# A change to a kernel

A Trainium2 kernel in raw Bass. Each change is traced through the code before it is run; then its result is given, and at the end why.

## The inputs

From the reference program:

~~~python
kernel_name = 'mk_sandwich_d1_jaxref_r4_e6cff5'
~~~

The reference program's inputs, by name, type and shape:

~~~text
L0_attn_x: float32 [8, 2048, 256]
L0_attn_Wk: float32 [256, 256]
L0_attn_Wq: float32 [256, 256]
L0_attn_Wv: float32 [256, 256]
L0_attn_Wo: float32 [256, 256]
L0_attn_bo: float32 [256]
L0_ffn_W_r: float32 [256, 256]
L0_ffn_W_k: float32 [256, 256]
L0_ffn_W_v: float32 [256, 256]
L0_ffn_mu_r: float32 [256]
L0_ffn_mu_k: float32 [256]
~~~

## The kernel

This version passes the check below. Parts that the changes do not touch are left out, as marked.

~~~python
from contextlib import ExitStack
import concourse.bass as bass
from concourse import mybir
F32 = mybir.dt.float32
F16 = mybir.dt.float16
ALU = mybir.AluOpType
ACT = mybir.ActivationFunctionType
AX = mybir.AxisListType
P = 128
HALF = P // 2
def sandwich(nc, x, Wk, Wq, Wv, Wo, bo, W_r, W_k, W_v, mu_r, mu_k, out):
    B, L, A = x.shape
    H, HS, M, ITERS = 16, 16, 64, 6
    KB = A // P
    HB = H // KB
    PAIRS, PB = H // 2, H // 2 // KB
    CH = 512
    NC, NT = L // CH, CH // P
    DEN = L // M
    TM = P // DEN
    EPS = 1e-5
    QSCALE = HS ** -0.5
    assert HS * HB == P and M == HALF and NC == 4 and NT == 4
    ctx = ExitStack()
    with ctx:
        def sb(name, shape, dt=F32, c=ctx):
            return c.enter_context(nc.sbuf_tensor(name, shape, dt))
        def sem(name):
            return ctx.enter_context(nc.semaphore(name))
        bank = [ctx.enter_context(nc.psum_tensor(f"bank{i}", [P, 512], F32)) for i in range(2)]
        wide = [ctx.enter_context(nc.psum_tensor(f"wide{i}", [P, 1024], F32)) for i in range(2)]
        acc = [ctx.enter_context(nc.psum_tensor(f"acc{i}", [P, 512], F32)) for i in range(2)]
        lm_dram = nc.dram_tensor("landmarks", [B, P, 4 * KB * M], F16).ap()
        zt_dram = nc.dram_tensor("inverse", [B, P, PAIRS * M], F32).ap()
        ident = sb("ident", [P, P])
        pool_w = sb("pool_w", [P, 2 * M - TM])
        head_mask = sb("head_mask", [P, HB])
        ones_pair = sb("ones_pair", [P, 2 * HS])
        ones32 = sb("ones32", [P, 32])
# ... lines 40 to 48 stand in the diff
        wo = sb("wo", [P, KB, A])
        wrT = sb("wrT", [P, KB, A])
        wkT = sb("wkT", [P, KB, A])
        wvT = sb("wvT", [P, KB, A])
        bo_all = sb("bo_all", [P, A])
# ... lines 54 to 56 left out
        eyes_made = sem("eyes_made")
        wT_full = sem("wT_full")
        wT_drained = sem("wT_drained")
        NCONST = 17
        NW = 7 + 1 + 2
        part1 = ctx.enter_context(ExitStack())
        GR = 4
# ... lines 64 to 70 stand in the diff
        rstd1 = [sb(f"rstd1{s}", [P, NTL], c=part1) for s in ROWS]
        pw = [sb(f"pw{s}", [P, NTL * (M + TM)], c=part1) for s in ROWS]
        stl = [sb(f"stl{s}", [M, 6], c=part1) for s in ROWS]
        mvl = [sb(f"mvl{s}", [M, 2], c=part1) for s in ROWS]
        xl = [sb(f"xl{s}", [M, A], c=part1) for s in ROWS]
        xlT = [sb(f"xlT{s}", [P, KB, M], c=part1) for s in ROWS]
        qlT = [sb(f"qlT{s}", [P, 2, KB, M], c=part1) for s in ROWS]
        lm16 = [sb(f"lm16{s}", [P, 4, KB, M], F16, c=part1) for s in ROWS]
        qbd = [sb(f"qbd{s}", [P, KB, HB, M], c=part1) for s in ROWS]
        X = [sb(f"X{s}", [P, PAIRS, M], c=part1) for s in ROWS]
        XT = [sb(f"XT{s}", [P, PAIRS, M], c=part1) for s in ROWS]
        mx = [sb(f"mx{s}", [P, PAIRS], c=part1) for s in ROWS]
        rsum1 = [sb(f"rsum1{s}", [P, PAIRS], c=part1) for s in ROWS]
        rcp1 = [sb(f"rcp1{s}", [P, PAIRS], c=part1) for s in ROWS]
        rc1 = [sb(f"rc1{s}", [P, 2, PAIRS], c=part1) for s in ROWS]
        cm = [sb(f"cm{s}", [PAIRS, 2, 2], c=part1) for s in ROWS]
# ... lines 87 to 118 stand in the diff
        block = ctx.enter_context(nc.Block())
        part1.close()
        xin = [sb(f"xin{i}", [P, NT, A], c=part2) for i in range(2)]
        xhat = [sb(f"xhat{i}", [P, NT, A], c=part2) for i in range(2)]
        xT = sb("xT", [P, KB, CH], c=part2)
        qh = sb("qh", [P, KB, L], F16, c=part2)
        ql = sb("ql", [P, KB, L], F16, c=part2)
        kh = sb("kh", [P, KB, L], F16, c=part2)
        kl = sb("kl", [P, KB, L], F16, c=part2)
# ... lines 128 to 130 left out
        nmax = sb("nmax", [P, KB, PB, P], F16, c=part2)
        m1 = sb("m1", [P, L // P, H], c=part2)
        m1T = sb("m1T", [P, CH], F16, c=part2)
        q_bd = sb("q_bd", [P, 2, KB, HB, M], F16, c=part2)
        kA_bd = sb("kA_bd", [P, 1, KB, HB, M], F16, c=part2)
# ... lines 136 to 157 left out
        held = {e: sem(f"held_{n}") for e, n in ((nc.sync.engine, "sp"), (nc.vector.engine, "dve"), (nc.gpsimd.engine, "pool"), (nc.tensor.engine, "pe"))}
        def hold(eng):
            eng.sem_inc(held[eng.engine], 1)
        class Norm:
# ... lines 162 to 184 left out
            def root(self, act, g, c):
# ... lines 186 to 190 left out
                nc.scalar.activation(self.rstd[c % self.copies][:, :], self.ln[:, :], ACT.Exp,
                                     scale=-0.5).then_inc(self.rstd_made, 1)
# ... lines 193 to 278 left out
        def part2_program(eng, stage):
# ... lines 280 to 291 left out
            for key in LAST:
                if key[0] in stage:
                    stage[key[0]](at, B - 1, key[1])
# ... lines 295 to 297 left out
        def _(sp):
            for w, (dst, src) in enumerate([(wq, Wq), (wk, Wk), (wv, Wv), (wo, Wo)]):
                sp.dma_start(dst[:, :, :], src.rearrange("(k p) n -> p k n", p=P)).then_inc(weights_in, 16)
            for w, src in enumerate([W_r, W_k, W_v]):
                sp.dma_start(wnat[:, w, :, :], src.rearrange("(k p) n -> p k n", p=P)).then_inc(weights_in, 16)
            sp.dma_start(bo_all[:, :], bo.rearrange("(a n) -> a n", a=1).to_broadcast([P, A])).then_inc(weights_in, 16)
            for w, src in enumerate([mu_r, mu_k]):
                sp.dma_start(mu[:, w, :], src.rearrange("(k p) -> p k", p=P),
                             allow_slow_non_contiguous=True).then_inc(weights_in, 16)
# ... lines 307 to 315 stand in the diff
                    sp.wait_ge(p_dve, of(dve_steps, i, "lmlo", s))
                    hold(sp)
                    sp.dma_start(lm_dram[bass.ds(n, 1)].rearrange("a p n -> p (a n)"),
# ... lines 319 to 328 stand in the diff
            sp.wait_ge(setup2, 6)
            def load_bd(dst, lo, key, b, done):
                n = 2 if lo else 1
                src = lm_dram[bass.ds(b, 1)].rearrange("a p (t w k m) -> p (a t) w k m", t=2, w=2, k=KB)
                for h in range(HB):
                    r = slice(h * HS, (h + 1) * HS)
                    for t in range(n):
                        sp.dma_start(dst[r, t, :, h, :], src[r, t, key, :, :]).then_inc(done, 16)
            def stage_X(at, b, c):
                if c == 0:
                    if not isinstance(b, int):
                        sp.wait_ge(m3_max, b)
                        hold(sp)
# ... lines 342 to 344 left out
                if not (isinstance(b, int) and c < 2):
                    sp.wait_ge(norm_x.applied, b * NC + c - 1)
                    hold(sp)
                src = x[bass.ds(b, 1), c * CH:(c + 1) * CH, :].rearrange("a (t p) n -> p (a t) n", p=P)
                sp.dma_start(xin[c % 2][:, :, :], src).then_inc(x_in[c % 2], 16)
            def stage_F(at, b, c):
                if c:
                    return
                if not isinstance(b, int):
                    sp.wait_ge(k_bd_free, b)
                    sp.wait_ge(zt_free, b)
                    hold(sp)
                load_bd(kE_bd, True, 1, b, kE_bd_in)
                sp.dma_start(zt[:, :, :].rearrange("p a m -> p (a m)"),
                             zt_dram[bass.ds(b, 1)].rearrange("a p n -> p (a n)")).then_inc(zt_in, 16)
            def stage_W(at, b, c):
                if not isinstance(b, int):
                    sp.wait_ge(q_bd_free, b + 1)
                    hold(sp)
                    load_bd(q_bd, True, 0, b + 1, q_bd_in)
            def stage_E(at, b, c):
                sp.wait_ge(xm_made, older(b, c))
                hold(sp)
                src = x[bass.ds(b, 1), c * CH:(c + 1) * CH, :].rearrange("a (t p) n -> p (a t) n", p=P)
                sp.dma_start(xres[c % 2][:, :, :], src).then_inc(res_in[c % 2], 16)
            def stage_GA(at, b, c):
                sp.wait_ge(fin_made, b * NC + c + 1)
                hold(sp)
                dst = out[bass.ds(b, 1), c * CH:(c + 1) * CH, :].rearrange("a (t p) n -> p (a t) n", p=P)
                sp.dma_start(dst, ob[c % 2][:, :, :]).then_inc(fin_out[c % 2], 16)
            part2_program(sp, {"X": stage_X, "F": stage_F, "W": stage_W, "E": stage_E, "GA": stage_GA})
            for i in range(2):
                sp.wait_ge(fin_out[i], 16 * B * NC // 2)
        @block.gpsimd
        def _(pool):
            g = nc.gpsimd
            g.memset(ident[:, :], 0.0).then_inc(const_made, 1)
            g.memset(pool_w[:, :], 1.0 / DEN).then_inc(const_made, 1)
# ... lines 383 to 390 left out
            g.affine_select(out=pool_w[:, :], in_=pool_w[:, :], compare_op=ALU.is_ge, fill=0.0, base=DEN * o,
                            pattern=[[-DEN, 2 * M - TM]], channel_multiplier=1).then_inc(const_made, 1)
# ... lines 393 to 407 left out
            ns = neg_sel[:, :, :].rearrange("k p (j m) -> k p j m", j=2)
            g.affine_select(out=ns, in_=ns, compare_op=ALU.not_equal, fill=-1.0, base=0,
                            pattern=[[-2, PAIRS], [-1, 2], [0, M]], channel_multiplier=1).then_inc(const_made, 1)
            g.memset(ones4[:, :], 0.0).then_inc(const_made, 1)
            pool.wait_ge(const_made, 15)
# ... lines 413 to 418 stand in the diff
            pool.wait_ge(zt_out, 16 * B)
            g.memset(q_bd[:, :, :, :, :], 0.0).then_inc(setup2, 1)
            g.memset(kA_bd[:, :, :, :, :], 0.0).then_inc(setup2, 1)
            g.memset(kE_bd[:, :, :, :, :], 0.0).then_inc(setup2, 1)
            g.memset(wbd[:, :, :, :], 0.0).then_inc(setup2, 1)
            g.memset(nmax[:, :, :, :], 0.0).then_inc(setup2, 1)
            g.memset(m1T[:, :], 0.0).then_inc(setup2, 1)
            def stage_OA(at, b, c):
# ... lines 427 to 430 left out
                g.tensor_tensor(xm[c % 3][:, :, :], yy[:, :, :], xres[c % 2][:, :, :],
                                ALU.add).then_inc(xm_made, 1)
            def stage_GA(at, b, c):
                pool.wait_ge(norm_f.applied, b * NC + c + 1)
                g.tensor_tensor(ob[c % 2][:, :, :], ob[c % 2][:, :, :], xm[c % 3][:, :, :],
                                ALU.add).then_inc(fin_made, 1)
            part2_program(pool, {"OA": stage_OA, "GA": stage_GA})
        @block.scalar
        def _(act):
            sc = nc.scalar
            nc.scalar.preload_act_table_set("natural_log_exp_and_others")
            for w, dst in enumerate([wrT, wkT, wvT]):
# ... lines 443 to 448 stand in the diff
                    sc.activation(ln1[s][:, :], mv1[s][:, :, 1], ACT.Ln, bias=EPS).then_inc(p_act, 1)
                    act.wait_ge(p_act, of(act_steps, i, "ln", s))
                    sc.activation(rstd1[s][:, :], ln1[s][:, :], ACT.Exp, scale=-0.5).then_inc(p_act, 1)
                for s in ROWS:
                    act.wait_ge(p_pe, of(pe_steps, i, "lT", s))
                    sc.activation(xlT[s][:, :, :], pb[s][1][:, 0:KB * M].rearrange("p (k m) -> p k m", k=KB),
                                  ACT.Copy).then_inc(p_act, 1)
                for s in ROWS:
                    act.wait_ge(p_pe, of(pe_steps, i, "qk", s))
                    qk = pb[s][0][:, 0:2 * KB * M].rearrange("p (a k m) -> p a k m", a=2, k=KB)
                    sc.activation(qlT[s][:, 0, :, :], qk[:, 0, :, :], ACT.Copy, scale=QSCALE).then_inc(p_act, 1)
                    sc.activation(qlT[s][:, 1, :, :], qk[:, 1, :, :], ACT.Copy).then_inc(p_act, 1)
                    act.wait_ge(p_act, of(act_steps, i, "kl", s))
                    act.wait_ge(lm_out, 16 * GR * i)
                    sc.activation(lm16[s][:, 0:2, :, :], qlT[s][:, :, :, :], ACT.Copy).then_inc(p_act, 1)
                for s in ROWS:
                    act.wait_ge(p_dve, of(dve_steps, i, "shift", s))
# ... lines 466 to 483 stand in the diff
            act.wait_ge(zt_out, 16 * B)
            def stage_X(at, b, c):
                if not (isinstance(b, int) and c < 2):
                    act.wait_ge(norm_x.applied, b * NC + c - 1)
                norm_x.root(act, b * NC + c, c)
            def stage_R(at, b, c):
                u, a = at["R", c].bank, at["R", c].acc
                for k in range(KB):
                    act.wait_ge(bank_full[k], u + 1)
                    sc.activation(xT[:, k, :], bank[k][:, :], ACT.Copy).then_inc(bank_drained[k], 1)
            def stage_A(at, b, c):
                u, a = at["A", c].bank, at["A", c].acc
                span = slice(c * CH, (c + 1) * CH)
                for k in range(KB):
                    act.wait_ge(bank_full[k], u + 1)
                    sc.activation(qh[:, k, span], bank[k][:, :], ACT.Copy, scale=QSCALE).then_inc(q_hi, 1)
                for k in range(KB):
                    act.wait_ge(acc_full[k], a + 1)
                    sc.activation(kh[:, k, span], acc[k][:, :], ACT.Copy).then_inc(k_hi, 1)
            def stage_F(at, b, c):
                u = at["F", 0].wide
                for t in range(c * NT, (c + 1) * NT):
# ... lines 506 to 508 left out
                    sc.activation(e3[t % 2][:, :], wide[t % 2][:, :], ACT.Exp).then_inc(wide_drained[t % 2], 1)
            def stage_W(at, b, c):
                a = at["W", 0].acc
                act.wait_ge(acc_full[0], a + 1)
                sc.activation(uT[:, :], acc[0][:, 0:KB * P], ACT.Copy).then_inc(acc_drained[0], 1)
                act.wait_ge(acc_full[1], a + 1)
                sc.activation(rs3[:, :], acc[1][:, 0:256], ACT.Copy).then_inc(acc_drained[1], 1)
            def stage_V(at, b, c):
                u = at["V", 0].bank
                for j in range(2):
# ... lines 519 to 521 left out
                    sc.activation(wbd[r, :, j, :], bank[j][r, 0:PAIRS * HS].rearrange("p (a d) -> p a d", a=PAIRS),
                                  ACT.Copy).then_inc(bank_drained[j], 1)
            def stage_D(at, b, c):
                u = at["D", c]
                for j in range(2):
                    act.wait_ge(bank_full[j], u.bank + 1)
                    sc.activation(m1T[0:H, j * 256:(j + 1) * 256], bank[j][0:H, 0:256],
                                  ACT.Copy).then_inc(bank_drained[j], 1)
# ... lines 530 to 535 left out
            def stage_H(at, b, c):
                u, n = at["H", c].bank, b * NC + c
                for k in range(KB):
                    act.wait_ge(bank_full[k], u + 1)
                    act.wait_ge(acc_drained[k], at["H", c].acc)
                    sc.activation(rc[:, k, :], bank[k][:, :], ACT.Ln).then_inc(bank_drained[k], 1)
                    act.wait_ge(bank_drained[k], u + 1)
                    sc.activation(rc[:, k, :], rc[:, k, :], ACT.Exp, scale=-1.0).then_inc(rc_made, 1)
# ... lines 544 to 548 left out
            def stage_T(at, b, c):
# ... lines 550 to 552 left out
                for k in range(KB):
                    act.wait_ge(bank_full[k], u + 1)
                    sc.activation(x2T[c % 2][:, k, 1:CH + 1], bank[k][:, :], ACT.Copy).then_inc(bank_drained[k], 1)
            def stage_G1(at, b, c):
                u, n = at["G1", c].bank, b * NC + c
                act.wait_ge(norm_f.stats_made, n)
                for j in range(2):
                    act.wait_ge(bank_full[j], u + 1)
                    sc.activation(sg[:, 2 * j:2 * j + 2, :], bank[j][:, :].rearrange("p (t n) -> p t n", t=2),
                                  ACT.Exp, scale=-1.0).then_inc(bank_drained[j], 1)
                for k in range(KB):
                    act.wait_ge(bank_full[k], u + 2)
                    sc.activation(ka[:, k, :], bank[k][:, :], ACT.Relu).then_inc(bank_drained[k], 1)
                for k in range(KB):
                    act.wait_ge(bank_drained[k], u + 2)
                ins = sc.activation(ka[:, :, :], ka[:, :, :], ACT.Square)
# ... lines 569 to 571 left out
                sc.activation(sg[:, :, :], sg[:, :, :], ACT.Ln, bias=1.0).then_inc(sg_ln, 1)
                act.wait_ge(sg_ln, n + 1)
                sc.activation(sg[:, :, :], sg[:, :, :], ACT.Exp, scale=-1.0).then_inc(sg_made, 1)
            def stage_G2(at, b, c):
                n = b * NC + c
                act.wait_ge(norm_f.applied, n)
                norm_f.root(act, n, c)
            part2_program(act, {"X": stage_X, "R": stage_R, "A": stage_A, "V": stage_V, "D": stage_D, "F": stage_F, "W": stage_W, "E": stage_E, "H": stage_H, "O": stage_O, "N": stage_N, "T": stage_T, "G1": stage_G1,
                                "G2": stage_G2})
        @block.vector
# ... lines 582 to 603 stand in the diff
                    for t in range(NTL):
                        ins = v.bn_aggr(mv1[s][:, t, :], st1[s][:, t, :])
                    ins.then_inc(p_dve, 1)
                for s in ROWS:
                    dve.wait_ge(p_act, of(act_steps, i, "rstd", s))
                    v.tensor_tensor(pw[s][:, :].rearrange("p (t c) -> p t c", t=NTL)[:, :, 0:TM],
                                    pool_w[:, M - TM:M].unsqueeze(1).to_broadcast([P, NTL, TM]),
# ... lines 611 to 617 stand in the diff
                    v.bn_aggr(mvl[s][:, :], stl[s][:, :]).then_inc(p_dve, 1)
                    done("mvl", s)
                    v.tensor_scalar(xl[s][:, :], pb[s][0][0:M, 0:A], mvl[s][:, 0:1], None,
                                    ALU.subtract).then_inc(p_dve, 1)
                for s in ROWS:
                    dve.wait_ge(p_act, of(act_steps, i, "lm", s))
                    v.tensor_tensor(lm16[s][:, 2:4, :, :], qlT[s][:, :, :, :], lm16[s][:, 0:2, :, :],
                                    ALU.subtract).then_inc(p_dve, 1)
                    for k in range(KB):
                        ins = v.tensor_tensor(qbd[s][:, k, :, :],
                                              qlT[s][:, 0, k, :].unsqueeze(1).to_broadcast([P, HB, M]),
                                              head_mask[:, :].unsqueeze(2).to_broadcast([P, HB, M]), ALU.mult)
# ... lines 630 to 635 stand in the diff
                                    ALU.subtract).then_inc(p_dve, 1)
                for s in ROWS:
                    dve.wait_ge(p_act, of(act_steps, i, "exp", s))
                    v.tensor_reduce(rsum1[s][:, :], X[s][:, :, :], AX.X, ALU.add).then_inc(p_dve, 1)
                    done("sum", s)
                    v.reciprocal(rcp1[s][:, :], rsum1[s][:, :]).then_inc(p_dve, 1)
                    done("rcp", s)
                    v.tensor_tensor(X[s][:, :, :], X[s][:, :, :], rcp1[s][:, :].unsqueeze(2).to_broadcast(full),
# ... lines 644 to 652 stand in the diff
                                    .rearrange("p (a h m) -> p a h m", a=2, h=2), AX.X, ALU.max).then_inc(p_dve, 1)
                    done("cm", s)
                    v.tensor_tensor(cg[s][:, 0, :], cm[s][:, 0, :], cm[s][:, 1, :], ALU.mult).then_inc(p_dve, 1)
                    done("cg", s)
                    v.reciprocal(cg[s][:, 1, :], cg[s][:, 0, :]).then_inc(p_dve, 1)
                    done("cr", s)
                    v.tensor_copy(gb[s][:, :, :], cg[s][:, 1, :].unsqueeze(2).to_broadcast([PAIRS, 2, M]))\
                        .then_inc(p_dve, 1)
                for s in ROWS:
                    dve.wait_ge(p_pe, of(pe_steps, i, "g", s))
# ... lines 663 to 689 stand in the diff
            dve.wait_ge(zt_out, 16 * B)
            def stage_X(at, b, c):
                dve.wait_ge(x_in[c % 2], 16 * (b * 2 + c // 2 + 1))
                norm_x.stats(dve, xin[c % 2], b * NC + c, c)
            def stage_XA(at, b, c):
# ... lines 695 to 697 left out
            def stage_A(at, b, c):
                u, n = at["A", c], b * NC + c
                span = slice(c * CH, (c + 1) * CH)
                for k in range(KB):
                    dve.wait_ge(q_hi, n * KB + k + 1)
                    v.scalar_tensor_tensor(out=ql[:, k, span], in0=bank[k][:, :], scalar=QSCALE, in1=qh[:, k, span],
                                           op0=ALU.mult, op1=ALU.subtract).then_inc(bank_drained[k], 1)
                for k in range(KB):
                    dve.wait_ge(k_hi, n * KB + k + 1)
                    v.tensor_tensor(kl[:, k, span], acc[k][:, :], kh[:, k, span],
                                    ALU.subtract).then_inc(acc_drained[k], 1)
# ... lines 709 to 712 left out
            def row_maxima(at, b, c, half):
                u = at[f"B{half + 1}", c]
                for j in (2 * half, 2 * half + 1):
                    dve.wait_ge(wide_full[j % 2], u.wide + 1)
                    v.tensor_reduce(m3[:, 2 * j:2 * j + 2, c], wide[j % 2][:, :].rearrange("p (a n) -> p a n", a=2),
                                    AX.X, ALU.max).then_inc(wide_drained[j % 2], 1)
            def token_maxima(at, b, c, half):
                u = at[f"C{half + 1}", c]
                for t in (2 * half, 2 * half + 1):
                    dve.wait_ge(wide_full[t % 2], u.wide + 1)
                    v.tensor_reduce(m1[:, c * NT + t, :], wide[t % 2][:, :].rearrange("p (h m) -> p h m", h=H),
                                    AX.X, ALU.max).then_inc(wide_drained[t % 2], 1)
            def stage_M(at, b, c):
                u = at["M", 0]
                dve.wait_ge(wide_drained[1], u.wide)
                v.tensor_reduce(m3m[:, :], m3[:, :, :], AX.X, ALU.max).then_inc(m3_max, 1)
                for k in range(KB):
                    dve.wait_ge(bank_full[k], u.bank + 1)
                    v.scalar_tensor_tensor(out=nmax[0:PB, k, :, :],
                                           in0=bank[k][0:PB, 0:P].unsqueeze(1).to_broadcast([PB, PB, P]), scalar=-1.0,
                                           in1=ident[0:PB, 0:PB].unsqueeze(2).to_broadcast([PB, PB, P]),
                                           op0=ALU.mult, op1=ALU.mult).then_inc(bank_drained[k], 1)
# ... lines 735 to 746 left out
            def stage_H(at, b, c):
                a, n = at["H", c].acc, b * NC + c
                for k in range(KB):
                    dve.wait_ge(acc_full[k], a + 1)
                    dve.wait_ge(rc_made, n * KB + k + 1)
                    v.tensor_tensor(oT[:, k, :], acc[k][:, :], rc[:, k, :], ALU.mult).then_inc(acc_drained[k], 1)
# ... lines 753 to 772 left out
            def stage_T(at, b, c):
# ... lines 774 to 783 left out
                v.tensor_tensor(dx[:, :, :], cur, prev, ALU.subtract).then_inc(dx_made, 1)
# ... lines 785 to 790 left out
            def stage_G2(at, b, c):
# ... lines 792 to 794 left out
                for j in range(2):
                    dve.wait_ge(bank_full[j], u + 1)
                    v.tensor_tensor(ob[c % 2][:, 2 * j:2 * j + 2, :], bank[j][:, :].rearrange("p (t n) -> p t n", t=2),
                                    sg[:, 2 * j:2 * j + 2, :], ALU.mult).then_inc(bank_drained[j], 1)
# ... lines 799 to 809 left out
        def _(pe):
            mm = nc.tensor.matmul
# ... lines 812 to 814 left out
            for w in range(3):
                if w >= 2:
                    pe.wait_ge(wT_drained, w - 1)
                for k in range(KB):
                    for o in range(KB):
                        ins = tr(wide[w % 2][:, k * A + o * P:k * A + (o + 1) * P],
                                 wnat[:, w, o, k * P:(k + 1) * P], ident[:, :])
                ins.then_inc(wT_full, 1)
            pe.wait_ge(wT_drained, 3)
            def heads(dst, left, right, sem_value=None):
                for a in range(PAIRS):
                    for j in range(2):
# ... lines 827 to 839 stand in the diff
                    for k in range(KB):
                        ins = tr(pb[s][1][:, k * M:(k + 1) * M], xl[s][:, k * P:(k + 1) * P], ident[0:M, 0:M])
                    ins.then_inc(p_pe, 1)
                for s in ROWS:
                    pe.wait_ge(p_act, of(act_steps, i, "xlT", s))
                    for a, w in enumerate((wq, wk)):
                        for o in range(KB):
                            for k in range(KB):
                                ins = mm(pb[s][0][:, (a * KB + o) * M:(a * KB + o + 1) * M],
                                         w[:, k, o * P:(o + 1) * P], xlT[s][:, k, :], start=(k == 0), stop=(k == KB - 1))
                    ins.then_inc(p_pe, 1)
                for s in ROWS:
                    pe.wait_ge(p_dve, of(dve_steps, i, "qbd", s))
                    for a in range(PAIRS):
                        k, j = a // PB, a % PB
                        ins = mm(pb[s][1][:, a * M:(a + 1) * M],
                                 qbd[s][:, k, 2 * j:2 * j + 2, :].rearrange("p h m -> p (h m)"), qlT[s][:, 1, k, :],
                                 start=True, stop=True)
                    ins.then_inc(p_pe, 1)
                for s in ROWS:
                    pe.wait_ge(p_dve, of(dve_steps, i, "X", s))
                    hold(pe)
                    heads(pb[s][0], X[s], lambda r, a: ident[r, r]).then_inc(p_pe, 1)
                for s in ROWS:
                    pe.wait_ge(p_dve, of(dve_steps, i, "cs", s))
                    for a in range(2):
                        ins = tr(pb[s][1][0:PAIRS, a * P:(a + 1) * P], rc1[s][:, a, :], ident[:, :])
                    ins.then_inc(p_pe, 1)
                for s in ROWS:
# ... lines 869 to 899 stand in the diff
                u, n = at["R", c], b * NC + c
                pe.wait_ge(norm_x.applied, n + 1)
                for k in range(KB):
                    pe.wait_ge(bank_drained[k], u.bank)
                    for t in range(NT):
                        ins = tr(bank[k][:, t * P:(t + 1) * P], xhat[c % 2][:, t, k * P:(k + 1) * P], ident[:, :])
                    ins.then_inc(bank_full[k], 1)
            def stage_A(at, b, c):
# ... lines 908 to 910 left out
                for w, dst, drained, n, full in ((wq, bank, bank_drained, u.bank, bank_full),
                                                 (wk, acc, acc_drained, u.acc, acc_full)):
                    for o in range(KB):
# ... lines 914 to 919 left out
                        ins.then_inc(full[o], 1)
# ... lines 921 to 956 left out
            def stage_M(at, b, c):
# ... lines 958 to 963 left out
                for k in range(KB):
                    tr(bank[k][0:PB, 0:P], m3m[:, k * PB:(k + 1) * PB], ident[:, :]).then_inc(bank_full[k], 1)
            def stage_F(at, b, c):
                u = at["F", 0]
                NTL = NC * NT
                def sums(t):
# ... lines 970 to 988 left out
                for t in range(c * NT, (c + 1) * NT):
                    pe.wait_ge(wide_drained[t % 2], u.wide + t // 2)
                    tok = slice(t * P, (t + 1) * P)
                    for k in range(KB):
                        dst = wide[t % 2][:, k * 512:(k + 1) * 512]
# ... lines 994 to 1037 left out
            def stage_E(at, b, c):
# ... lines 1039 to 1044 left out
                for j in range(PAIRS // 2):
                    pe.wait_ge(wide_drained[j % 2], u.wide + j // 2)
                    for i2 in range(2):
                        a = 2 * j + i2
                        k, q = a // PB, a % PB
                        dst = wide[j % 2][:, i2 * CH:(i2 + 1) * CH]
# ... lines 1051 to 1079 left out
            def stage_O(at, b, c):
# ... lines 1081 to 1083 left out
                for j in range(2):
                    pe.wait_ge(bank_drained[j], u)
                    for t in range(2):
                        dst = bank[j][:, t * A:(t + 1) * A]
# ... lines 1088 to 1152 left out
~~~

## The check

Each version is built for the chip and then run in the instruction-level simulator with its race detector on. The run must end, and the outputs must be finite and agree with the reference within bounds. A version can fail by a data race, a semaphore race, a deadlock, NaN or inf, wrong values, a read of memory that it has not written, or a refusal by the build. The simulator fills memory that was never written with NaN and refuses most reads of bytes that still belong to an earlier tile.

## Change 1, to the kernel above

~~~diff
--- before.py
+++ after.py
@@ -40,9 +40,10 @@
         ones4 = sb("ones4", [P, P], F16)
         neg_sel = sb("neg_sel", [P, PAIRS, P], F16)
         eye = sb("eye", [P, M])
-        eye7 = sb("eye7", [P, M])
-        eye15 = sb("eye15", [P, M])
-        eye13 = sb("eye13", [P, M])
+        ident16 = sb("ident16", [P, P], F16)
+        eye7 = sb("eye7", [P, M], F16)
+        eye15 = sb("eye15", [P, M], F16)
+        eye13 = sb("eye13", [P, M], F16)
         wq = sb("wq", [P, KB, A])
         wk = sb("wk", [P, KB, A])
         wv = sb("wv", [P, KB, A])
@@ -64,7 +65,7 @@
         ROWS = range(GR)
         NTL = NC * NT
         wnat = sb("wnat", [P, 3, KB, A], c=part1)
-        x1in = [sb(f"x1in{s}", [P, NTL, A], c=part1) for s in ROWS]
+        x1in = [sb(f"x1in{i}", [P, NTL, A], c=part1) for i in range(2)]
         st1 = [sb(f"st1{s}", [P, NTL, 6], c=part1) for s in ROWS]
         mv1 = [sb(f"mv1{s}", [P, NTL, 2], c=part1) for s in ROWS]
         ln1 = [sb(f"ln1{s}", [P, NTL], c=part1) for s in ROWS]
@@ -87,32 +88,41 @@
         cg = [sb(f"cg{s}", [PAIRS, 2, 2], c=part1) for s in ROWS]
         gb = [sb(f"gb{s}", [PAIRS, 2, M], c=part1) for s in ROWS]
         gcol = [sb(f"gcol{s}", [P, PAIRS], c=part1) for s in ROWS]
-        Z = [sb(f"Z{s}", [P, PAIRS, M], c=part1) for s in ROWS]
-        ZT = [sb(f"ZT{s}", [P, PAIRS, M], c=part1) for s in ROWS]
-        SS = [sb(f"SS{s}", [P, PAIRS, M], c=part1) for s in ROWS]
-        T1 = [sb(f"T1{s}", [P, PAIRS, M], c=part1) for s in ROWS]
-        T2 = [sb(f"T2{s}", [P, PAIRS, M], c=part1) for s in ROWS]
-        T3 = [sb(f"T3{s}", [P, PAIRS, M], c=part1) for s in ROWS]
+        XS, ZS, SS = 64.0, 16.0, 16.0
+        XT_bd = [sb(f"XT_bd{s}", [P, PAIRS, 2, P], F16, c=part1) for s in ROWS]
+        ST_d = [sb(f"ST_d{s}", [P, PAIRS, 2, M], F16, c=part1) for s in ROWS]
+        ST_bd = [sb(f"ST_bd{s}", [P, PAIRS, 2, P], F16, c=part1) for s in ROWS]
+        Z_d = [sb(f"Z_d{s}", [P, PAIRS, 2, M], F16, c=part1) for s in ROWS]
+        ZT_d = [sb(f"ZT_d{s}", [P, PAIRS, 2, M], F16, c=part1) for s in ROWS]
+        ZT_bd = [sb(f"ZT_bd{s}", [P, PAIRS, 2, P], F16, c=part1) for s in ROWS]
         pb = [[bank[0][:, :], bank[1][:, :]], [wide[0][:, 0:512], wide[0][:, 512:1024]],
               [wide[1][:, 0:512], wide[1][:, 512:1024]], [acc[0][:, :], acc[1][:, :]]]
         p_in = [sem(f"p_in{s}") for s in ROWS]
+        p_pooled = sem("p_pooled")
+        p_zero = sem("p_zero")
         p_pe = sem("p_pe")
         p_act = sem("p_act")
         p_dve = sem("p_dve")
         lm_out = sem("lm_out")
         zt_out = sem("zt_out")
-        pe_steps = ([(n, s) for n in ("pooled", "lT", "qk", "logits", "XT", "sums", "g") for s in ROWS]
-                    + [(n, i, s) for i in range(ITERS) for names in (["S"], ["ST1"], ["ST2"], ["Z", "ZT"])
+        pe_steps = ([(n, s) for n in ("lT", "qk", "logits", "XT", "sums", "g") for s in ROWS]
+                    + [(n, i, s) for i in range(ITERS) for names in (["S"], ["T2"], ["T3"], ["Z", "ZT"])
                        for s in ROWS for n in names if not (n == "Z" and i == ITERS - 1)])
-        act_steps = ([(n, s) for names in (["ln", "rstd"], ["xlT"], ["ql", "kl", "lm"], ["exp"], ["XT"])
+        act_steps = ([(n, s) for names in (["ln", "rstd"], ["xlT"], ["ql", "kl", "lm"], ["exp"], ["XT", "XThi"],
+                                           ["Zhi", "ZThi"])
                       for s in ROWS for n in names]
-                     + [(n, i, s) for i in range(ITERS) for n in ("S", "Z") for s in ROWS
-                        if not (n == "Z" and i == ITERS - 1)])
+                     + [(n, i, s) for i in range(ITERS) for names in (["S"], ["ZTbd"], ["T2"], ["T3"], ["Z", "ZT"])
+                        for s in ROWS for n in names
+                        if not (n in ("Z", "ZT", "ZTbd") and i == ITERS - 1)])
         dve_steps = ([(n, s) for names in (["st", "mv"], ["pw"], ["stl", "mvl", "xl"], ["lmlo", "qbd"],
-                                           ["max", "shift"], ["sum", "rcp", "X", "rs"], ["cs"],
-                                           ["cm", "cg", "cr", "gb"], ["gcol", "ZT", "Z"])
+                                           ["max", "shift"], ["sum", "rcp", "X", "rs"], ["cs", "XTlo", "XTbd"],
+                                           ["cm", "cg", "cr", "gb"], ["gcol", "gX", "gXT"], ["Zlo", "ZTlo"])
                       for s in ROWS for n in names]
-                     + [(n, i, s) for i in range(ITERS) for n in ("T1", "T2", "T3", "ZT") for s in ROWS])
+                     + [(n, i, s) for i in range(ITERS)
+                        for names in (["Slo", "Sbd"], ["T2lo"], ["T3lo", "T3bd"], ["Zlo", "ZTlo"])
+                        for s in ROWS for n in names if not (n == "Zlo" and i == ITERS - 1)])
+        def pm(t):
+            return t.rearrange("p (a m) -> p a m", a=PAIRS)
         def of(steps, i, *key):
             return i * len(steps) + steps.index(key) + 1
         part2 = ctx.enter_context(ExitStack())
@@ -307,9 +317,9 @@
             with sp.Fori(0, B // GR) as i:
                 for s in ROWS:
                     n = i * GR + s
-                    sp.wait_ge(p_pe, of(pe_steps, i, "pooled", s) - of(pe_steps, 0, "pooled", s))
+                    sp.wait_ge(p_pooled, i * GR + max(s - 1, 0))
                     hold(sp)
-                    sp.dma_start(x1in[s][:, :, :], x[bass.ds(n, 1)].rearrange("a (t p) n -> p (a t) n", p=P))\
+                    sp.dma_start(x1in[s % 2][:, :, :], x[bass.ds(n, 1)].rearrange("a (t p) n -> p (a t) n", p=P))\
                         .then_inc(p_in[s], 16)
                 for s in ROWS:
                     n = i * GR + s
@@ -319,10 +329,10 @@
                                  lm16[s][:, :, :, :].rearrange("p a k m -> p (a k m)")).then_inc(lm_out, 16)
                 for s in ROWS:
                     n = i * GR + s
-                    sp.wait_ge(p_dve, of(dve_steps, i, "ZT", ITERS - 1, s))
+                    sp.wait_ge(p_dve, of(dve_steps, i, "ZTlo", ITERS - 1, s))
                     hold(sp)
                     sp.dma_start(zt_dram[bass.ds(n, 1)].rearrange("a p n -> p (a n)"),
-                                 ZT[s][:, :, :].rearrange("p a m -> p (a m)")).then_inc(zt_out, 16)
+                                 X[s][:, :, :].rearrange("p a m -> p (a m)")).then_inc(zt_out, 16)
             sp.wait_ge(lm_out, 16 * B)
             sp.wait_ge(zt_out, 16 * B)
             sp.wait_ge(p_pe, len(pe_steps) * B // GR)
@@ -413,6 +423,9 @@
             g.memset(ones4[0:PB, :], 1.0).then_inc(const_made, 1)
             pool.wait_ge(const_made, 7)
             g.tensor_tensor(eye[:, :], ident[:, 0:M], ident[:, M:P], ALU.add).then_inc(const_made, 1)
+            for s in ROWS:
+                for t in (XT_bd, ST_bd, ZT_bd):
+                    g.memset(t[s][:, :, :, :], 0.0).then_inc(p_zero, 1)
             pool.wait_ge(p_pe, len(pe_steps) * B // GR)
             pool.wait_ge(p_dve, len(dve_steps) * B // GR)
             pool.wait_ge(lm_out, 16 * B)
@@ -443,6 +456,7 @@
                 act.wait_ge(wT_full, w + 1)
                 sc.activation(dst[:, :, :], wide[w % 2][:, 0:KB * A].rearrange("p (k n) -> p k n", k=KB),
                               ACT.Copy).then_inc(wT_drained, 1)
+            act.wait_ge(p_zero, 3 * GR)
             with act.Fori(0, B // GR) as i:
                 for s in ROWS:
                     act.wait_ge(p_dve, of(dve_steps, i, "mv", s))
@@ -466,18 +480,37 @@
                     sc.activation(X[s][:, :, :], X[s][:, :, :], ACT.Exp).then_inc(p_act, 1)
                 for s in ROWS:
                     act.wait_ge(p_pe, of(pe_steps, i, "XT", s))
-                    sc.activation(XT[s][:, :, :], pb[s][0].rearrange("p (a m) -> p a m", a=PAIRS),
-                                  ACT.Copy).then_inc(p_act, 1)
+                    sc.activation(XT[s][:, :, :], pm(pb[s][0]), ACT.Copy).then_inc(p_act, 1)
+                    act.wait_ge(p_act, of(act_steps, i, "XT", s))
+                    sc.activation(ST_d[s][:, :, 0, :], XT[s][:, :, :], ACT.Copy, scale=XS).then_inc(p_act, 1)
+                for s in ROWS:
+                    act.wait_ge(p_dve, of(dve_steps, i, "gXT", s))
+                    sc.activation(Z_d[s][:, :, 0, :], XT[s][:, :, :], ACT.Copy, scale=ZS).then_inc(p_act, 1)
+                    sc.activation(ZT_d[s][:, :, 0, :], X[s][:, :, :], ACT.Copy, scale=ZS).then_inc(p_act, 1)
+                def high(name, it, s, dst, src, scale):
+                    act.wait_ge(p_pe, of(pe_steps, i, name, it, s))
+                    sc.activation(dst[s][:, :, 0, :], pm(src), ACT.Copy, scale=scale).then_inc(p_act, 1)
                 for it in range(ITERS):
                     for s in ROWS:
-                        act.wait_ge(p_pe, of(pe_steps, i, "S", it, s))
-                        sc.activation(SS[s][:, :, :], pb[s][0].rearrange("p (a m) -> p a m", a=PAIRS),
-                                      ACT.Copy).then_inc(p_act, 1)
+                        high("S", it, s, ST_d, pb[s][0], SS / (XS * ZS))
                     if it < ITERS - 1:
                         for s in ROWS:
-                            act.wait_ge(p_pe, of(pe_steps, i, "Z", it, s))
-                            sc.activation(Z[s][:, :, :], pb[s][1].rearrange("p (a m) -> p a m", a=PAIRS),
-                                          ACT.Copy, scale=0.25).then_inc(p_act, 1)
+                            if it == 0:
+                                act.wait_ge(p_dve, of(dve_steps, i, "ZTlo", s))
+                            else:
+                                act.wait_ge(p_dve, of(dve_steps, i, "ZTlo", it - 1, s))
+                            for j in range(2):
+                                r = slice(j * HALF, (j + 1) * HALF)
+                                ins = sc.activation(ZT_bd[s][r, :, :, j * M:(j + 1) * M], ZT_d[s][r, :, :, :], ACT.Copy)
+                            ins.then_inc(p_act, 1)
+                    for s in ROWS:
+                        high("T2", it, s, ST_d, pb[s][1], -1.0 / SS)
+                    for s in ROWS:
+                        high("T3", it, s, ST_d, pb[s][0], 1.0 / SS)
+                    if it < ITERS - 1:
+                        for s in ROWS:
+                            high("Z", it, s, Z_d, pb[s][1], 0.25 / SS)
+                            high("ZT", it, s, ZT_d, pb[s][0], 0.25 / SS)
             act.wait_ge(p_pe, len(pe_steps) * B // GR)
             act.wait_ge(p_dve, len(dve_steps) * B // GR)
             act.wait_ge(lm_out, 16 * B)
@@ -582,22 +615,22 @@
         def _(dve):
             v = nc.vector
             dve.wait_ge(const_made, NCONST)
-            for dst, scale in ((eye7, 7.0), (eye15, 15.0), (eye13, 13.0)):
+            v.tensor_copy(ident16[:, :], ident[:, :]).then_inc(eyes_made, 1)
+            for dst, scale in ((eye7, -7.0 * SS), (eye15, 15.0 * SS * SS), (eye13, 13.0 * SS * SS)):
                 v.tensor_scalar(dst[:, :], eye[:, :], scale, None, ALU.mult).then_inc(eyes_made, 1)
-            dve.wait_ge(eyes_made, 3)
+            dve.wait_ge(eyes_made, 4)
             full = [P, PAIRS, M]
-            def pm(t):
-                return t.rearrange("p (a m) -> p a m", a=PAIRS)
             for s in ROWS:
                 v.memset(pw[s][:, :], 0.0).then_inc(eyes_made, 1)
-            dve.wait_ge(eyes_made, 3 + GR)
+            dve.wait_ge(eyes_made, 4 + GR)
+            dve.wait_ge(p_zero, 3 * GR)
             with dve.Fori(0, B // GR) as i:
                 def done(*k):
                     dve.wait_ge(p_dve, of(dve_steps, i, *k))
                 for s in ROWS:
                     dve.wait_ge(p_in[s], 16 * (i + 1))
                     for t in range(NTL):
-                        ins = v.bn_stats(st1[s][:, t, :], x1in[s][:, t, :])
+                        ins = v.bn_stats(st1[s][:, t, :], x1in[s % 2][:, t, :])
                     ins.then_inc(p_dve, 1)
                     done("st", s)
                     hold(dve)
@@ -611,7 +644,7 @@
                                     rstd1[s][:, :].unsqueeze(2).to_broadcast([P, NTL, TM]),
                                     ALU.mult).then_inc(p_dve, 1)
                 for s in ROWS:
-                    dve.wait_ge(p_pe, of(pe_steps, i, "pooled", s))
+                    dve.wait_ge(p_pooled, i * GR + s + 1)
                     v.bn_stats(stl[s][:, :], pb[s][0][0:M, 0:A]).then_inc(p_dve, 1)
                     done("stl", s)
                     hold(dve)
@@ -630,6 +663,7 @@
                     ins.then_inc(p_dve, 1)
                 for s in ROWS:
                     dve.wait_ge(p_pe, of(pe_steps, i, "logits", s))
+                    dve.wait_ge(zt_out, 16 * GR * i)
                     v.tensor_reduce(mx[s][:, :], pm(pb[s][1]), AX.X, ALU.max).then_inc(p_dve, 1)
                     done("max", s)
                     v.tensor_tensor(X[s][:, :, :], pm(pb[s][1]), mx[s][:, :].unsqueeze(2).to_broadcast(full),
@@ -644,9 +678,21 @@
                                     ALU.mult).then_inc(p_dve, 1)
                     done("X", s)
                     v.tensor_reduce(rc1[s][:, 0, :], X[s][:, :, :], AX.X, ALU.add).then_inc(p_dve, 1)
+                def low(hi_key, dst, src, scale):
+                    dve.wait_ge(p_act, of(act_steps, i, *hi_key))
+                    v.scalar_tensor_tensor(out=dst[:, :, 1, :], in0=src, scalar=scale, in1=dst[:, :, 0, :],
+                                           op0=ALU.mult, op1=ALU.subtract).then_inc(p_dve, 1)
+                def blocks(lo_key, dst, src):
+                    done(*lo_key)
+                    for j in range(2):
+                        r = slice(j * HALF, (j + 1) * HALF)
+                        ins = v.tensor_copy(dst[r, :, :, j * M:(j + 1) * M], src[r, :, :, :])
+                    ins.then_inc(p_dve, 1)
                 for s in ROWS:
                     dve.wait_ge(p_act, of(act_steps, i, "XT", s))
                     v.tensor_reduce(rc1[s][:, 1, :], XT[s][:, :, :], AX.X, ALU.add).then_inc(p_dve, 1)
+                    low(("XThi", s), ST_d[s], XT[s][:, :, :], XS)
+                    blocks(("XTlo", s), XT_bd[s], ST_d[s])
                 for s in ROWS:
                     dve.wait_ge(p_pe, of(pe_steps, i, "sums", s))
                     v.tensor_reduce(cm[s][:, :, :], pb[s][1][0:PAIRS, 0:2 * P]
@@ -663,27 +709,28 @@
                     v.tensor_copy(gcol[s][:, :], pb[s][1][:, 0:PAIRS]).then_inc(p_dve, 1)
                     done("gcol", s)
                     gc = gcol[s][:, :].unsqueeze(2).to_broadcast(full)
-                    dve.wait_ge(zt_out, 16 * GR * i)
-                    v.tensor_tensor(ZT[s][:, :, :], X[s][:, :, :], gc, ALU.mult).then_inc(p_dve, 1)
-                    v.tensor_tensor(Z[s][:, :, :], XT[s][:, :, :], gc, ALU.mult).then_inc(p_dve, 1)
-                def eyeb(t):
-                    return t[:, :].unsqueeze(1).to_broadcast(full)
+                    v.tensor_tensor(X[s][:, :, :], X[s][:, :, :], gc, ALU.mult).then_inc(p_dve, 1)
+                    v.tensor_tensor(XT[s][:, :, :], XT[s][:, :, :], gc, ALU.mult).then_inc(p_dve, 1)
+                for s in ROWS:
+                    low(("Zhi", s), Z_d[s], XT[s][:, :, :], ZS)
+                    low(("ZThi", s), ZT_d[s], X[s][:, :, :], ZS)
                 for it in range(ITERS):
                     for s in ROWS:
-                        dve.wait_ge(p_act, of(act_steps, i, "S", it, s))
-                        v.scalar_tensor_tensor(out=T1[s][:, :, :], in0=SS[s][:, :, :], scalar=-1.0, in1=eyeb(eye7),
-                                               op0=ALU.mult, op1=ALU.add).then_inc(p_dve, 1)
+                        low(("S", it, s), ST_d[s], pm(pb[s][0]), SS / (XS * ZS))
+                        blocks(("Slo", it, s), ST_bd[s], ST_d[s])
                     for s in ROWS:
-                        dve.wait_ge(p_pe, of(pe_steps, i, "ST1", it, s))
-                        v.scalar_tensor_tensor(out=T2[s][:, :, :], in0=pm(pb[s][1]), scalar=-1.0, in1=eyeb(eye15),
-                                               op0=ALU.mult, op1=ALU.add).then_inc(p_dve, 1)
+                        low(("T2", it, s), ST_d[s], pm(pb[s][1]), -1.0 / SS)
                     for s in ROWS:
-                        dve.wait_ge(p_pe, of(pe_steps, i, "ST2", it, s))
-                        v.scalar_tensor_tensor(out=T3[s][:, :, :], in0=pm(pb[s][0]), scalar=-1.0, in1=eyeb(eye13),
-                                               op0=ALU.mult, op1=ALU.add).then_inc(p_dve, 1)
+                        low(("T3", it, s), ST_d[s], pm(pb[s][0]), 1.0 / SS)
+                        blocks(("T3lo", it, s), ST_bd[s], ST_d[s])
                     for s in ROWS:
-                        dve.wait_ge(p_pe, of(pe_steps, i, "ZT", it, s))
-                        v.tensor_scalar(ZT[s][:, :, :], pm(pb[s][0]), 0.25, None, ALU.mult).then_inc(p_dve, 1)
+                        if it < ITERS - 1:
+                            low(("Z", it, s), Z_d[s], pm(pb[s][1]), 0.25 / SS)
+                            low(("ZT", it, s), ZT_d[s], pm(pb[s][0]), 0.25 / SS)
+                        else:
+                            dve.wait_ge(p_pe, of(pe_steps, i, "ZT", it, s))
+                            v.tensor_scalar(X[s][:, :, :], pm(pb[s][0]), 0.25 / (SS * ZS), None,
+                                            ALU.mult).then_inc(p_dve, 1)
             dve.wait_ge(p_act, len(act_steps) * B // GR)
             dve.wait_ge(p_pe, len(pe_steps) * B // GR)
             dve.wait_ge(lm_out, 16 * B)
@@ -827,13 +874,22 @@
                         r = slice(j * HALF, (j + 1) * HALF)
                         ins = mm(dst[r, a * M:(a + 1) * M], left[r, a, :], right(r, a), start=True, stop=True)
                 return ins
+            pe.wait_ge(eyes_made, 4)
+            def product(dst, left, right, added=()):
+                for a in range(PAIRS):
+                    terms = [(l(a), r) for l, r in added]
+                    terms += [(left[:, a, 0, :], right[:, a, 0, :]), (left[:, a, 0, :], right[:, a, 1, :]),
+                              (left[:, a, 1, :], right[:, a, 0, :])]
+                    for n, (l, r) in enumerate(terms):
+                        ins = mm(dst[:, a * M:(a + 1) * M], l, r, start=(n == 0), stop=(n == len(terms) - 1))
+                return ins
             with pe.Fori(0, B // GR) as i:
                 for s in ROWS:
                     pe.wait_ge(p_dve, of(dve_steps, i, "pw", s))
                     for t in range(NTL):
-                        ins = mm(pb[s][0][0:M, 0:A], pw[s][:, t * M:(t + 1) * M], x1in[s][:, t, :],
+                        ins = mm(pb[s][0][0:M, 0:A], pw[s][:, t * M:(t + 1) * M], x1in[s % 2][:, t, :],
                                  start=(t == 0), stop=(t == NTL - 1))
-                    ins.then_inc(p_pe, 1)
+                    ins.then_inc(p_pooled, 1)
                 for s in ROWS:
                     pe.wait_ge(p_dve, of(dve_steps, i, "xl", s))
                     hold(pe)
@@ -869,31 +925,27 @@
                     pe.wait_ge(p_dve, of(dve_steps, i, "gb", s))
                     mm(pb[s][1][:, 0:PAIRS], gb[s][:, :, :].rearrange("p h m -> p (h m)"), ident[0:PAIRS, 0:PAIRS],
                        start=True, stop=True).then_inc(p_pe, 1)
-                def rhs(t):
-                    return lambda r, a: t[r, a, :]
                 for it in range(ITERS):
                     for s in ROWS:
-                        if it == 0:
-                            pe.wait_ge(p_dve, of(dve_steps, i, "Z", s))
-                        else:
-                            pe.wait_ge(p_act, of(act_steps, i, "Z", it - 1, s))
-                            pe.wait_ge(p_dve, of(dve_steps, i, "ZT", it - 1, s))
-                        hold(pe)
-                        heads(pb[s][0], XT[s], rhs(Z[s])).then_inc(p_pe, 1)
+                        key = ("ZTlo", s) if it == 0 else ("ZTlo", it - 1, s)
+                        pe.wait_ge(p_dve, of(dve_steps, i, *key))
+                        product(pb[s][0], XT_bd[s], Z_d[s]).then_inc(p_pe, 1)
                     for s in ROWS:
-                        pe.wait_ge(p_dve, of(dve_steps, i, "T1", it, s))
-                        hold(pe)
-                        heads(pb[s][1], SS[s], rhs(T1[s])).then_inc(p_pe, 1)
+                        pe.wait_ge(p_dve, of(dve_steps, i, "Sbd", it, s))
+                        product(pb[s][1], ST_bd[s], ST_d[s],
+                                [(lambda a: ident16[:, :], eye15[:, :]),
+                                 (lambda a: ST_bd[s][:, a, 0, :], eye7[:, :]),
+                                 (lambda a: ST_bd[s][:, a, 1, :], eye7[:, :])]).then_inc(p_pe, 1)
                     for s in ROWS:
-                        pe.wait_ge(p_dve, of(dve_steps, i, "T2", it, s))
-                        hold(pe)
-                        heads(pb[s][0], SS[s], rhs(T2[s])).then_inc(p_pe, 1)
+                        pe.wait_ge(p_dve, of(dve_steps, i, "T2lo", it, s))
+                        product(pb[s][0], ST_bd[s], ST_d[s],
+                                [(lambda a: ident16[:, :], eye13[:, :])]).then_inc(p_pe, 1)
                     for s in ROWS:
-                        pe.wait_ge(p_dve, of(dve_steps, i, "T3", it, s))
-                        hold(pe)
+                        pe.wait_ge(p_dve, of(dve_steps, i, "T3bd", it, s))
                         if it < ITERS - 1:
-                            heads(pb[s][1], ZT[s], rhs(T3[s])).then_inc(p_pe, 1)
-                        heads(pb[s][0], T3[s], rhs(ZT[s])).then_inc(p_pe, 1)
+                            pe.wait_ge(p_act, of(act_steps, i, "ZTbd", it, s))
+                            product(pb[s][1], ZT_bd[s], ST_d[s]).then_inc(p_pe, 1)
+                        product(pb[s][0], ST_bd[s], ZT_d[s]).then_inc(p_pe, 1)
             pe.wait_ge(p_act, len(act_steps) * B // GR)
             pe.wait_ge(p_dve, len(dve_steps) * B // GR)
             def stage_R(at, b, c):
~~~

### Trace

1. The diff, hunk by hunk.
- Constants: new `ident16`; `eye7`, `eye15`, `eye13` become F16.
- `x1in` falls from four buffers (one per row) to two, indexed `s % 2`.
- `Z, ZT, SS, T1, T2, T3` go. F16 `XT_bd, ST_d, ST_bd, Z_d, ZT_d, ZT_bd` arrive; `SS` becomes a float. New semaphores `p_pooled`, `p_zero`; step lists rewritten, `pooled` leaving `pe_steps`.
- SP: load gate on `p_pooled`; stores come from `X[s]`.
- Pool: twelve memsets on `p_zero`.
- ACT: waits on `p_zero`; new copies into the high halves and `ZT_bd`.
- DVE: `ident16`, rescaled eyes, `x1in[s % 2]`, `p_pooled` wait, `zt_out` wait moved earlier, `low` and `blocks`.
- PE: `product` replaces `heads` in the iteration; the pooled matmul increments `p_pooled`.

2. Space. H = 16 and HB = 8 give KB = 2, A = 256, PAIRS = 8, NTL = 16. One `x1in` is 16·256·4 = 16 KiB per partition, so two fewer save 32 KiB. Six fp32 tensors at 2 KiB over four rows save 48 KiB. The added F16 tensors are 4+2+4+2+2+4 = 18 KiB over four rows, 72 KiB. Part 1 shrinks by 8 KiB. The constants change by +256 − 384 bytes. Space is no obstacle.

3. Operands of `product`. Is each legal for TensorE? `left[:, a, 0, :]` is [128,128] F16, the right side [128,64] F16, and the output `dst[:, a*M:(a+1)*M]` is 64 fp32 columns of one bank. `ident16` with `eye15` is the same dtype. The constants 3840, 3328 and −112 are finite in F16. The DVE `low` reads one PSUM tensor and one SBUF tensor, within the limit of one PSUM input that the Trainium skill (PSUM page) states. Nothing here stops a build.

4. Zero fill. Who writes the off-diagonal blocks of `XT_bd`, `ST_bd`, `ZT_bd`? Pool issues 4·3 memsets, each `.then_inc(p_zero, 1)`, total 12. ACT and DVE wait `p_zero` ≥ `3 * GR` = 12 before their loops. PE reads the block tensors only after DVE or ACT steps that follow that wait. Closed.

5. `eyes_made`. The `ident16` copy and three scaled eyes give 4; DVE waits 4 and only then issues the `pw` memsets, reaching 8. PE waits 4, so no `pw` memset can stand in for an eye. Closed.

6. The SP loads, first trip. The gate is `sp.wait_ge(p_pooled, i * GR + max(s - 1, 0))`. At i = 0:
- s = 0: needs 0, loads `x1in[0]`, `p_in[0]` reaches 16.
- s = 1: needs 0, loads `x1in[1]`, `p_in[1]` reaches 16.
- s = 2: needs 1, would reload `x1in[0]`.
- s = 3: needs 2, would reload `x1in[1]`.
As protection of the buffers the numbers are right: row 2 overwrites row 0's bytes only once row 0 has been pooled. At i = 1, s = 0 needs 4, after row 2 of the earlier trip was pooled. No overwrite hazard is visible.

7. Who raises `p_pooled`, and after what? The only increment is on PE: `ins.then_inc(p_pooled, 1)`, after `pe.wait_ge(p_dve, of(dve_steps, i, "pw", s))`. `dve_steps` begins with `["st", "mv"]` for all four rows, indices 0 to 7, followed by `["pw"]`. So `of(dve_steps, 0, "pw", 0)` = 8 + 1 = 9. PE cannot pool row 0 until `p_dve` is 9.

8. Can DVE reach 9 with only two rows loaded? Its code is one `for s in ROWS` containing `dve.wait_ge(p_in[s], 16 * (i + 1))`, the `bn_stats` sequence (st) and the `bn_aggr` sequence (mv). Only after that whole loop comes the separate `for s in ROWS` with `dve.wait_ge(p_act, of(act_steps, i, "rstd", s))` and the `pw` multiply. Run by hand at i = 0:
- s = 0: `p_in[0]` = 16; st and mv give `p_dve` = 1, 2.
- s = 1: `p_in[1]` = 16; `p_dve` = 3, 4.
- s = 2: waits `p_in[2]` ≥ 16, with SP still holding that load.
DVE stops at `p_dve` = 4.

9. Could another engine release it? ACT finishes ln and rstd for rows 0 and 1 and waits for `mv` of row 2, `p_dve` ≥ 6. PE waits for 9. SP waits for `p_pooled` ≥ 1, which is 0. `p_in[2]` is raised only by the SP load behind that wait. Pool, after its setup, waits on the final `p_pe` total and raises neither. The cycle is SP (row 2 load) → PE (pool row 0) → DVE (pw of row 0, behind st of row 2) → SP. It does not depend on timing: each wait is in one engine's program order.

10. Does the old text show what held this open? The removed gate was `of(pe_steps, i, "pooled", s) - of(pe_steps, 0, "pooled", s)`, which is 0 at i = 0, and every row had its own buffer. All four loads went out at once, so phase order by rows did no harm. The new gate ties row 2 to row 0's pooling while the DVE phases still run all rows.

11. Remaining places, briefly. `X[s]` is now the store source; DVE's `zt_out` wait of `16 * GR * i` precedes the next trip's write to `X[s]`. `ST_d` is rewritten by ACT only after the PE product that read it (`S`, `T2`, `T3` waits). DVE's `low` reads PSUM after ACT's high copy, by the `p_act` wait. These lie past the stall in any case.

12. Weighing. Operands, space and zero fill give no ground for a refusal, and no hazard is found before the stall. The wait cycle of steps 6 to 9 closes on the first trip under every schedule, before any iteration runs. The forecast is a deadlock with `p_dve` at 4 and `p_pooled` at 0.

Verdict before the run: it deadlocks (chance of passing: 2 in 100).

### Result

The version deadlocked.

~~~text
DeadlockException: Deadlock detected!
simulate(): machine quiescent with 53 timeline(s) still parked — deadlock:
  core 0 I-2391: parked on SemWait { wait: SyncWait { sync_type: semaphore, id: 107, ant_name: Some("p_in2"), wait_mode: sem_ge_reg, wait_value: None, wait_reg: Some("DVE_tmp_2312") }, receive_overhead_ns: 7 }
  core 0 I-4842: parked on SemWait { wait: SyncWait { sync_type: semaphore, id: 113, ant_name: Some("p_dve"), wait_mode: sem_ge_reg, wait_value: None, wait_reg: Some("PE_tmp_4839") }, receive_overhead_ns: 29 }
[cut]
~~~

## Trying a fix

Steps 8 and 9 found it: `DVE_tmp_2312` is DVE's wait on `p_in2`, and `PE_tmp_4839` is PE's wait on `p_dve`; the rest is cut. With two `x1in` buffers, each row's `pw` must precede the next row's statistics, in code and in `dve_steps`.

~~~diff
--- before.py
+++ after.py
@@ -115,5 +115,5 @@
                         for s in ROWS for n in names
                         if not (n in ("Z", "ZT", "ZTbd") and i == ITERS - 1)])
-        dve_steps = ([(n, s) for names in (["st", "mv"], ["pw"], ["stl", "mvl", "xl"], ["lmlo", "qbd"],
+        dve_steps = ([(n, s) for names in (["st", "mv", "pw"], ["stl", "mvl", "xl"], ["lmlo", "qbd"],
                                            ["max", "shift"], ["sum", "rcp", "X", "rs"], ["cs", "XTlo", "XTbd"],
                                            ["cm", "cg", "cr", "gb"], ["gcol", "gX", "gXT"], ["Zlo", "ZTlo"])
@@ -638,5 +638,4 @@
                         ins = v.bn_aggr(mv1[s][:, t, :], st1[s][:, t, :])
                     ins.then_inc(p_dve, 1)
-                for s in ROWS:
                     dve.wait_ge(p_act, of(act_steps, i, "rstd", s))
                     v.tensor_tensor(pw[s][:, :].rearrange("p (t c) -> p t c", t=NTL)[:, :, 0:TM],
~~~

Row 0's `pw` becomes step 3, reachable after row 0's load and `rstd`; PE then pools it and `p_pooled` = 1 releases row 2. Row 3 follows row 1 likewise. ACT already works row by row, and `of` recounts every wait. The two buffers and the space total stay. The remaining risk is a fault in the F16 iteration that the stall hid; its step orders and scales agree on recount. Chance of passing: 83 in 100.

The patched version passed the check.

The run confirms that the stall is gone and that the F16 iteration behind it passes; the patched version was not run on a chip. Both buffers stay, but the patch adds more order than needed: "each row's `pw` must precede the next row's statistics" is false, as only row s + 2 needs row s pooled. An overlap of row 1's statistics with row 0's `rstd` is given up. "`of` recounts every wait" is false for `p_in` and `p_pooled`.

## Why change 1 failed

The rule, from the code, is that an engine stuck at a wait cannot issue what stands behind it. Before the change, a buffer per row and a gate of 0 on the first trip let DVE finish all rows' statistics before any pooling. A chip would hang too (not run); the Trainium skill's page on debugging hangs lists an unsatisfiable set of semaphore waits as a cause.

The trace in hindsight. The forecast was right; steps 7 to 9 decided it.

Step 3 is too broad in one sentence: in the `XThi`, `Zhi` and `ZThi` calls `low` reads two SBUF tensors and none in PSUM, which the limit also allows. The failing run ended before the iteration, so it settles nothing about step 11; the patched version's pass does so for the simulator.

To carry over. When a change makes buffers fewer than the rows a phase loops over and gates reloads on a later phase, run the first trip and check that the consumer can reach the releasing step before it waits for the reloaded row.
